# A change to a kernel

A Trainium2 kernel in raw Bass. Each change is traced through the code before it is run; then its result is given, and at the end why.

## The inputs

The reference program's inputs, by name, type and shape:

~~~text
x: float32 [2048, 256]
adj: int32 [2048, 2048]
L0_gnn_W: float32 [256, 256]
L1_gnn_W_nb: float32 [256, 256]
L1_gnn_b_nb: float32 [256]
L1_gnn_W_line: float32 [256, 256]
L1_gnn_b_line: float32 [256]
L2_gnn_W: float32 [256, 256]
L2_gnn_attn: float32 [512, 1]
L3_gnn_WQ: float32 [256, 256]
L3_gnn_WK: float32 [256, 256]
L3_gnn_WV: float32 [256, 256]
L3_gnn_we: float32 [1, 32]
L3_gnn_be: float32 [1]
~~~

## The kernel

This version passes the check below. Parts that the changes do not touch are left out, as marked.

~~~python
from contextlib import ExitStack
import numpy as np
import concourse.bass as bass
from concourse import mybir
ALU = mybir.AluOpType
ACT = mybir.ActivationFunctionType
F32 = mybir.dt.float32
F16 = mybir.dt.float16
BF16 = mybir.dt.bfloat16
F8 = mybir.dt.float8e4
U8 = mybir.dt.uint8
U16 = mybir.dt.uint16
# ... lines 13 to 16 left out
P = 128
N, D, H = 2048, 256, 8
DH = D // H
T = N // P
K = D // P
CH = 512
C = N // CH
TC = CH // P
# ... lines 25 to 27 left out
NEG = -(2.0 ** 120)
# ... lines 29 to 32 left out
UNIT_UP = 2.0 ** 13
E_UP = 2.0 ** 14
UNIT_DOWN = 0.5 / UNIT_UP ** 2
# ... lines 36 to 38 left out
W0, WNB, WLINE, W2, WQ, WK, WV, WS, WE = range(9)
# ... lines 40 to 45 left out
A_XB = A_UB + 4 * N
A_F = A_XB + 4 * N
A_X = A_F + 24576
# ... lines 49 to 51 left out
def adjacency_net(nc, x, adj, weights, attn, b_nb, b_line, we, be, out, stop):
    with ExitStack() as ctx:
        def sb(name, shape, dt):
            return ctx.enter_context(nc.sbuf_tensor(name, shape, dt))
        def sem(name):
            return ctx.enter_context(nc.semaphore(name))
        arena = sb("arena", [P, A_END], U8)
        SIZE = {F32: 4, F16: 2, BF16: 2, F8: 1, U8: 1, U16: 2, I32: 4, U32: 4}
        def at(offset, shape, dt):
            n = SIZE[dt]
            for s in shape:
                n *= s
            a = arena[:, offset:offset + n]
            if dt is not U8:
                a = a.bitcast(dt)
            if len(shape) == 2:
                a = a.rearrange("p (a b) -> p a b", a=shape[0])
            if len(shape) == 3:
                a = a.rearrange("p (a b c) -> p a b c", a=shape[0], b=shape[1])
            if len(shape) == 4:
                a = a.rearrange("p (a b c d) -> p a b c d", a=shape[0], b=shape[1], c=shape[2])
            return a
# ... lines 74 to 77 left out
        xs = at(A_X, [T, D], F32)
# ... lines 79 to 101 left out
        cols = sb("cols", [P, 8, T], F32)
        s12 = sb("s12", [P, T, 2], F32)
        tiny = sb("tiny", [P, 16], F32)
        wmax, wpow, wup, kG, kL, kI = (wsc[:, i, :] for i in range(6))
        veps, std, r2, nbias, nsq, ucol, acol, bcol = (cols[:, i, :] for i in range(8))
        psum = ctx.enter_context(nc.psum_tensor("psum", [P, 8, CH], F32))
# ... lines 108 to 113 left out
        def stage_end(eng, k):
            eng.drain().then_inc(barrier_sem, 1)
            eng.wait_ge(barrier_sem, 5 * k)
# ... lines 117 to 129 left out
        def load_sync(sp):
            with sp.Fori(0, T // 4) as i:
                for b in range(4):
                    sp.wait_ge(bb_ok, i * 4 + b + 1)
                    sp.dma_start(adjb[b], adj_t[:, bass.ds(i * 4 + b, 1), :]).then_inc(adj_ld[b], 16)
            sp.dma_start(xs, x_t).then_inc(x_ld, 16)
        def load_weights(eng):
            for i, w in enumerate(weights):
                eng.dma_start(wraw[:, i], w.rearrange("(k p) o -> p k o", p=P)).then_inc(w_ld, 16)
            a = attn.rearrange("(a d) o -> (o a) d", a=2)
            for i in range(2):
                eng.dma_start(ab[:, i], a[i].partition_broadcast(P)).then_inc(w_ld, 16)
            for i in range(4):
                eng.dma_start(wec[DH * i:DH * i + DH, :], we.rearrange("o d -> d o")).then_inc(w_ld, 16)
            eng.dma_start(bec[:], be.partition_broadcast(P)).then_inc(w_ld, 16)
        def keep_tile(eng, copy, i, b):
            n = i * 4 + b
            eng.wait_ge(bb_ok, n + 5)
            eng.sem_inc(gate if b % 2 == 0 else gate_pool, 1)
            copy(no_edge[:, bass.ds(n, 1), :].rearrange("p a j -> p (a j)"), bb[b % 2]).then_inc(m_ok[b % 2], 1)
        def load_pool(pool):
# ... lines 151 to 158 left out
            nc.gpsimd.tensor_scalar(off_diag[:], ident32[:], -1.0, 1.0, ALU.mult, ALU.add).then_inc(consts_ok, 1)
# ... lines 160 to 164 left out
            pool.sem_inc(m_ok[1], 1)
# ... lines 166 to 168 left out
        def load_tensor(pe):
            pe.wait_ge(consts_ok, 3)
            pe.sem_inc(tp_ok, 2)
# ... lines 172 to 178 left out
        def load_scalar(act):
            load_weights(act)
            act.sem_inc(mt_ok, 2)
            act.sem_inc(m_ok[0], 1)
            def copy(dst, src):
                return act.activation(dst, src, ACT.Copy)
            with act.Fori(0, T // 4) as i:
                for b in range(4):
# ... lines 187 to 189 left out
                    act.sem_inc(gate, 1)
# ... lines 191 to 193 left out
        def load_vector(dve):
# ... lines 195 to 210 left out
            dve.sem_inc(bb_ok, 4)
# ... lines 212 to 245 left out
            dve.wait_ge(consts_ok, 6 + H)
# ... lines 247 to 251 left out
        class Front:
            def __init__(self, name):
# ... lines 254 to 259 left out
                self.post_a = sem(name + "_post_act")
                self.post_v = sem(name + "_post_dve")
                self.a0, self.std_ok = sem(name + "_a"), sem(name + "_std")
            def vector(self, dve):
                dve.wait_ge(x_ld, 16)
                for t in range(T):
                    dve.bn_stats(st6[:, t], xs[:, t]).then_inc(self.stats, 1)
# ... lines 267 to 270 left out
                dve.tensor_scalar(veps, mv[:, :, 1], EPS, None, ALU.add).then_inc(self.stats, 1)
                dve.wait_ge(self.std_ok, 1)
                dve.reciprocal(nsq, std).then_inc(self.stats, 1)
# ... lines 274 to 292 left out
            def scalar(self, act):
# ... lines 294 to 296 left out
                def relu(g):
                    if g >= 2:
                        act.wait_ge(self.split_ok, 2 * (g - 1))
                    for t in range(TC):
                        i = TC * g + t
                        act.activation(h32[g % 2][:, t], xs[:, i], ACT.Relu, scale=r2[:, i:i + 1],
                                       bias=nbias[:, i:i + 1]).then_inc(self.h_ok, 1)
                def turn(g):
# ... lines 305 to 307 left out
                    act.activation(hT[g % 2].rearrange("p a b c -> p (a b c)"), tp(g % 2), ACT.Copy
# ... lines 309 to 321 left out
            def tensor(self, pe):
                def turn(g):
# ... lines 324 to 326 left out
                    for hl in range(2):
                        for k in range(K):
                            for t in range(TC):
                                c = ((hl * K + k) * TC + t) * P
                                last = pe.transpose(tp(g % 2)[:, c:c + P], hn[g % 2][:, hl, t, P * k:P * k + P],
# ... lines 332 to 345 left out
        def product(pe, dst, lhs, rhs):
            n = 0
            for a, b in TERMS:
                for k in range(K):
                    last = pe.matmul(dst, lhs(a, k), rhs(b, k), start=(n == 0), stop=(n == len(TERMS) * K - 1))
                    n += 1
            return last
        def lin_bank(t):
            return psum[:, 4 + t, :]
        def linear_rows(w, n, front):
            def linear(pe, g):
# ... lines 357 to 363 stand in the diff
                return last
            return linear
        gf = at(A_UB, [T, D], F32)
        WhnT = at(A_R3, [2, K, N], F16)
        u_b = at(A_UB, [N], F32)
        whn32 = [at(A_F + 4096 * b, [TC, D], F32) for b in range(2)]
        whn = [at(A_F + 8192 + 4096 * b, [2, TC, D], F16) for b in range(2)]
        junk = at(A_F + 18432, [D], F32)
        l0b_v, l0b_a, l0b_t = sem("l0_unit_rows"), sem("l0_unit_kept"), sem("l0_unit_turned")
        l0n, l0n_a, l0u = sem("l0_norms"), sem("l0_sqrt"), sem("l0_u")
        l0u_a = sem("l0_u_kept")
        def l0_post_act(act, g):
            f = fronts[0]
            act.wait_ge(f.lin_ok, g + 1)
            act.activation(gf[:, TC * g:TC * g + TC], psum[:, 4:8, 0:D], ACT.Copy, scale=G_DOWN).then_inc(f.post_a, 1)
        def l0_post_dve(dve, g):
            f = fronts[0]
            dve.wait_ge(f.post_a, g + 1)
            i = TC * g
            dve.tensor_copy(G[:, i:i + TC, 0, 0:D], gf[:, i:i + TC]).then_inc(f.post_v, 1)
            dve.wait_ge(f.post_v, 2 * g + 1)
            dve.tensor_tensor(G[:, i:i + TC, 1, 0:D], gf[:, i:i + TC], G[:, i:i + TC, 0, 0:D], ALU.subtract
                              ).then_inc(f.post_v, 1)
        def l0_unit_vector(dve):
            for t in range(T):
                dve.wait_ge(l0n, t) if t else None
                dve.tensor_tensor_reduce(junk, gf[:, t], gf[:, t], 1.0, 0.0, ALU.mult, ALU.add, nsq[:, t:t + 1]
# ... lines 391 to 393 left out
            dve.tensor_scalar(tiny[:, 2:3], kG[:, W0:W0 + 1].bitcast(I32), 2.0 ** -23, -127.0, ALU.mult, ALU.add
                              ).then_inc(l0n, 1)
            dve.wait_ge(l0n_a, 2)
            dve.reciprocal(ucol, std).then_inc(l0n, 1)
            dve.wait_ge(l0n, T + 3)
            dve.tensor_scalar(tiny[:, 3:4], tiny[:, 2:3], LN2 / 2, None, ALU.mult).then_inc(l0n, 1)
            dve.wait_ge(l0n, T + 4)
            dve.tensor_scalar(acol, bcol, 0.25, tiny[:, 3:4], ALU.mult, ALU.add).then_inc(l0n, 1)
            dve.wait_ge(l0n, T + 5)
            dve.tensor_scalar(bcol, acol, -0.5 * float(np.log(L0_EPS)), None, ALU.add).then_inc(l0n, 1)
            for g in range(C):
# ... lines 405 to 414 left out
                dve.tensor_tensor(whn[b][:, 1], whn32[b], whn[b][:, 0], ALU.subtract).then_inc(l0b_v, 1)
                dve.wait_ge(l0b_v, 6 * g + 6)
        def l0_unit_tensor(pe):
            for g in range(C):
# ... lines 419 to 421 left out
                for hl in range(2):
                    for k in range(K):
                        for t in range(TC):
                            c = ((hl * K + k) * TC + t) * P
                            last = pe.transpose(tp(g % 2)[:, c:c + P], whn[g % 2][:, hl, t, P * k:P * k + P],
                                                ident16[:])
                last.then_inc(l0b_t, 1)
            for g in range(C):
                if g == 0:
                    pe.wait_ge(fronts[0].post_a, C)
                for t in range(TC):
                    i = TC * g + t
                    last = pe.matmul(psum[:, 4 + g, P * t:P * t + P], acol[:, i:i + 1].to_broadcast([P, P]), ident32[:],
                                     start=True, stop=True)
                last.then_inc(l0u, 1)
        def l0_unit_scalar(act):
            act.wait_ge(l0n, T + 1)
            act.activation(std, veps, ACT.Sqrt).then_inc(l0n_a, 1)
            act.activation(bcol, veps, ACT.Ln).then_inc(l0n_a, 1)
            for g in range(C):
                act.wait_ge(l0b_t, g + 1)
                act.activation(WhnT[:, :, :, CH * g:CH * g + CH], tp(g % 2).rearrange("p (a b c) -> p a b c", a=2, b=K),
                               ACT.Copy).then_inc(l0b_a, 1)
            for g in range(C):
                act.wait_ge(l0u, g + 1)
                act.wait_ge(l0b_v, 6 * C)
                act.activation(u_b[:, CH * g:CH * g + CH], psum[:, 4 + g, :], ACT.Copy).then_inc(l0u_a, 1)
# ... lines 449 to 458 stand in the diff
                self.den = sem(name + "_den")
                self.rec = sem(name + "_rec")
                self.sim = sem(name + "_sim")
                self.num = sem(name + "_num")
                self.hi = sem(name + "_hi")
                self.lo = sem(name + "_lo")
                self.summed = sem(name + "_summed")
                self.taken = sem(name + "_taken")
                self.ep = sem(name + "_epilogue")
# ... lines 468 to 481 stand in the diff
            last.then_inc(A.summed, 1)
        def l0_tensor(pe):
            A = A0
            pe.sem_inc(A.scores, 3)
            pe.sem_inc(A.summed, 3)
            with pe.Fori(0, C) as c:
                def scores(j):
                    pe.wait_ge(A.sim, c * T + j + 1)
                    dst = psum[:, S_BANK[j % 3], :]
                    pe.matmul(dst, ident[:], no_edge_T[:, j, bass.ds(c * CH, CH)], start=True, stop=False)
                    m = 0
                    for a, b in TERMS:
                        for k in range(K):
                            m += 1
                            last = pe.matmul(dst, WhnT[:, a, k, P * j:P * j + P], WhnT[:, b, k, bass.ds(c * CH, CH)],
                                             start=False, stop=(m == 3 * K))
# ... lines 498 to 500 left out
                for j in range(T):
                    if j + 2 < T:
                        scores(j + 2)
                    av_step(pe, A, c, j)
        def l0_scalar(act):
            A = A0
            act.sem_inc(A.den, 3)
            act.sem_inc(A.num, 3)
            act.sem_inc(A.hi, 3)
            with act.Fori(0, C) as c:
                def den_(j):
                    act.wait_ge(A.sim, c * T + j + 2)
                    act.sem_inc(gate, 1)
                    act.activation(den[j % 2], u_b[:, bass.ds(c * CH, CH)], ACT.Tanh, bias=bcol[:, j:j + 1]
                                   ).then_inc(A.den, 1)
                den_(0)
                den_(1)
                for j in range(T):
                    n = c * T + j
                    act.wait_ge(A.sim, n + 4)
# ... lines 521 to 527 stand in the diff
            A = A0
            dve.sem_inc(A.sim, 3)
            dve.sem_inc(A.lo, 3)
            dve.sem_inc(A.taken, 1)
            dve.sem_inc(A.ep, 1)
            with dve.Fori(0, C) as c:
# ... lines 534 to 540 stand in the diff
                    dve.wait_ge(A.den, n + 4)
                    dve.wait_ge(A.scores, n + 4)
                    dve.wait_ge(A.hi, n + 2)
                    dve.scalar_tensor_tensor(sim[j % 2], den[j % 2], ABOVE_ONE, psum[:, S_BANK[j % 3], :],
                                             ALU.add, ALU.mult).then_inc(A.sim, 1)
                    if j >= 1:
                        lo_(j - 1)
                lo_(T - 1)
                dve.wait_ge(A.summed, c * T + T + 3)
                for t in range(TC):
                    o = psum[:, t, :]
                    k0 = 3 * t
                    dve.wait_ge(A.ep, c * 12 + k0 + 1)
                    dve.reciprocal(tiny[:, 0:1], o[:, D:D + 1]).then_inc(A.ep, 1)
                    dve.wait_ge(A.ep, c * 12 + k0 + 2)
                    dve.tensor_scalar(tiny[:, 1:2], tiny[:, 0:1], kG[:, W0:W0 + 1], None, ALU.mult).then_inc(A.ep, 1)
                    dve.wait_ge(A.ep, c * 12 + k0 + 3)
                    x_i = xs[:, bass.ds(c * TC + t, 1), :].rearrange("p a d -> p (a d)")
                    last = dve.scalar_tensor_tensor(x_i, o[:, 0:D], tiny[:, 1:2], x_i, ALU.mult, ALU.add
                                                    ).then_inc(A.ep, 1)
                dve.wait_ge(A.ep, c * 12 + 13)
                dve.sem_inc(A.taken, 1)
        class Spread:
            def __init__(self, name, bank):
                self.bank, self.out, self.kept = bank, sem(name + "_out"), sem(name + "_kept")
            def tensor(self, pe, col):
                for g in range(C):
                    for t in range(TC):
                        last = pe.matmul(psum[:, self.bank + g, P * t:P * t + P],
                                         col(TC * g + t).to_broadcast([P, P]), ident32[:], start=True, stop=True)
                    last.then_inc(self.out, 1)
            def scalar(self, act, dst):
                for g in range(C):
                    act.wait_ge(self.out, g + 1)
                    act.activation(dst[:, CH * g:CH * g + CH], psum[:, self.bank + g, :], ACT.Copy
                                   ).then_inc(self.kept, 1)
        gfb = [at(A_UB + 4096 * b, [TC, D], F32) for b in range(2)]
        zline = at(A_XB, [TC, D], F32)
        b_rows = at(A_XB + 4096, [2, D], F32)
        z_t = at(A_XB + 6144, [D], F32)
        b_ld = sem("bias_loaded")
        def l1_load(sp):
            sp.dma_start(b_rows[:, 0], b_nb.partition_broadcast(P)).then_inc(b_ld, 16)
            sp.dma_start(b_rows[:, 1], b_line.partition_broadcast(P)).then_inc(b_ld, 16)
        def split_post_act(i):
            def post(act, g):
                f = fronts[i]
                act.wait_ge(f.lin_ok, g + 1)
                if g >= 2:
                    act.wait_ge(f.post_v, f.per_v * (g - 1))
                act.activation(gfb[g % 2], psum[:, 4:8, 0:D], ACT.Copy, scale=G_DOWN).then_inc(f.post_a, 1)
                if i == 2:
                    act.activation(s12[:, TC * g:TC * g + TC, :], psum[:, 4:8, D:D + 2], ACT.Identity,
                                   scale=kL[:, WS:WS + 1]).then_inc(f.post_a, 1)
            return post
        def split_post_dve(i):
# ... lines 597 to 618 stand in the diff
        keep = [at(A_R3 + 4096 * b, [N], BF16) for b in range(2)]
        keepT = [at(A_R3 + 8192 + 4096 * b, [T, P], BF16) for b in range(2)]
        cap = at(A_UB, [N], BF16)
        e_ok, run_ok, keep_ok = sem("l1_edges"), sem("l1_count"), sem("l1_keep")
        kt_ok, ktc_ok, agg_ok = sem("l1_keep_turned"), sem("l1_keepT"), sem("l1_summed")
        l1_c, l1_share, l1_out = sem("l1_consts"), sem("l1_share"), sem("l1_out")
        rate, some = ucol, std
        def need(eng, s, v):
            if not isinstance(v, int) or v > 0:
                eng.wait_ge(s, v)
        def has(n, delay):
            return not isinstance(n, int) or 0 <= n - delay < T
        def l1_steps(eng, step):
            for n in range(4):
                step(n, n % 2)
            with eng.Fori(2, T // 2) as i:
# ... lines 635 to 638 left out
        def l1_scalar(act):
            def step(n, b):
                if has(n, 0):
                    need(act, run_ok, n - 1)
                    act.sem_inc(gate, 1)
                    act.activation(edge[b], no_edge[:, bass.ds(n, 1), :].rearrange("p a j -> p (a j)"), ACT.Copy,
                                   scale=-1.0, bias=1.0).then_inc(e_ok, 1)
                if has(n, 1):
                    need(act, kt_ok, n)
                    need(act, agg_ok, n - 2)
                    act.activation(keepT[1 - b].rearrange("p j i -> p (j i)"), tp(1 - b, BF16), ACT.Copy
                                   ).then_inc(ktc_ok, 1)
            l1_steps(act, step)
        def l1_vector(dve):
            def step(n, b):
                total = run[b][:, N:N + 1]
                if has(n, 0):
# ... lines 656 to 658 left out
                    dve.tensor_tensor_scan(run[b][:, 1:N + 1], edge[b], cap, 0.0, ALU.add, ALU.min
                                           ).then_inc(run_ok, 1)
                if has(n, 3):
# ... lines 662 to 664 left out
                    dve.scalar_tensor_tensor(z_t, psum[:, 5 - b, 0:D], rate[:, bass.ds(n - 3, 1)], b_rows[:, 0],
                                             ALU.mult, ALU.add).then_inc(l1_out, 1)
                if has(n, 0):
                    need(dve, run_ok, n + 1)
                    dve.tensor_scalar(tiny[:, 0:1], total, 1.0, None, ALU.max).then_inc(l1_share, 1)
# ... lines 670 to 672 left out
                if has(n, 0):
                    need(dve, l1_share, n * 4 + 1)
                    dve.reciprocal(tiny[:, 1:2], tiny[:, 0:1]).then_inc(l1_share, 1)
                if has(n, 3):
                    x_i = xs[:, bass.ds(n - 3, 1), :].rearrange("p a d -> p (a d)")
# ... lines 678 to 680 left out
                if has(n, 0):
# ... lines 682 to 684 left out
                    dve.tensor_scalar(some[:, bass.ds(n, 1)], total, 1.0, None, ALU.min).then_inc(l1_share, 1)
# ... lines 686 to 698 left out
        def l1_tensor(pe):
            def step(n, b):
# ... lines 701 to 707 left out
                if has(n, 2):
                    need(pe, ktc_ok, n - 1)
                    need(pe, l1_out, n * 3 - 11)
                    for j in range(T):
                        for hl in range(2):
                            last = pe.matmul(psum[:, 4 + b, 0:D], keepT[b][:, j], G[:, j, hl, 0:D],
                                             start=(j == 0 and hl == 0), stop=(j == T - 1 and hl == 1))
                    last.then_inc(agg_ok, 1)
            l1_steps(pe, step)
        s2_b = at(A_UB, [N], F32)
        a_b = at(A_R3, [N], F32)
        b_b = at(A_R3 + 8192, [N], F32)
        colsum = at(A_XB, [D + 2], F32)
        mneg = [at(A_F + 4096 * b, [N], BF16) for b in range(2)]
        mjunk = [at(A_F + 8192 * (b + 1), [N], F32) for b in range(2)]
        mxcol, s2fifth, empty = nsq, r2, nbias
# ... lines 724 to 726 left out
        def l2_pre_vector(dve):
            dve.wait_ge(spread_s2.kept, C)
            for t in range(T):
# ... lines 730 to 732 left out
                dve.tensor_tensor_reduce(mjunk[t % 2], mneg[t % 2], s2_b, 1.0, 2 * NEG, ALU.add, ALU.max,
# ... lines 734 to 741 left out
            step(dve.tensor_tensor(acol, s1, mxcol, ALU.add))
            step(dve.scalar_tensor_tensor(bcol, acol, 0.2, acol, ALU.mult, ALU.max))
            step(dve.tensor_tensor(acol, s1, bcol, ALU.subtract))
            step(dve.scalar_tensor_tensor(bcol, s1, 0.2, bcol, ALU.mult, ALU.subtract))
            step(dve.tensor_scalar(empty, mxcol, 0.5 * NEG, None, ALU.is_lt))
            step(dve.tensor_scalar(s2fifth, s12[:, :, 1], 0.2, None, ALU.mult))
        def l2_pre_tensor(pe):
            spread_s2.tensor(pe, lambda i: s12[:, i, 1:2])
            for j in range(T):
                for hl in range(2):
                    last = pe.matmul(psum[:, 0, 0:D + 1], ones16[:], G[:, j, hl, 0:D + 1],
                                     start=(j == 0 and hl == 0), stop=(j == T - 1 and hl == 1))
            last.then_inc(cs_ok, 1)
            pe.wait_ge(spread_s2.kept, C)
# ... lines 756 to 759 left out
        def l2_pre_scalar(act):
            spread_s2.scalar(act, s2_b)
            for t in range(T):
                if t >= 2:
                    act.wait_ge(mx_ok, t - 1)
                act.activation(mneg[t % 2], no_edge[:, t], ACT.Copy, scale=NEG).then_inc(mneg_ok, 1)
            act.wait_ge(cs_ok, 1)
            act.activation(colsum[:, 0:D + 1], psum[:, 0, 0:D + 1], ACT.Copy).then_inc(csk_ok, 1)
            spread_a.scalar(act, a_b)
            spread_b.scalar(act, b_b)
# ... lines 770 to 783 stand in the diff
                    act.activation(den[j % 2], b_b[:, bass.ds(c * CH, CH)], ACT.Identity, bias=s2fifth[:, j:j + 1]
                                   ).then_inc(A.den, 1)
                fifth(0)
                fifth(1)
                for j in range(T):
                    n = c * T + j
                    act.wait_ge(A.sim, n + 4)
                    act.wait_ge(A.lo, n + 2)
# ... lines 792 to 814 stand in the diff
                    dve.wait_ge(A.den, n + 4)
                    dve.wait_ge(A.num, n + 2)
                    dve.scalar_tensor_tensor(sim[j % 2], a_b[:, bass.ds(c * CH, CH)], s12[:, j, 1:2], den[j % 2],
                                             ALU.add, ALU.max).then_inc(A.rec, 1)
                    dve.wait_ge(A.rec, n + 4)
                    dve.tensor_tensor(sim[j % 2], sim[j % 2],
                                      no_edge_T[:, j, bass.ds(c * CH, CH)], ALU.add
# ... lines 822 to 854 stand in the diff
        k4 = at(A_K4, [H, N], F16)
        q_lin = sem("f3_qk_linear")
        vf = zline
        def l3_linear(pe, g):
            f = fronts[3]
            if g >= 1:
                pe.wait_ge(f.post_a, 3 * g)
            for w, bank in ((wsq, 4), (wsk, 6)):
                for d in range(K):
                    last = product(pe, psum[:, bank + d, :], lambda hl, k: w[:, hl, k, P * d:P * d + P],
                                   lambda hl, k: hT[g % 2][:, hl, k])
            last.then_inc(q_lin, 1)
            pe.wait_ge(f.post_a, 3 * g + 1)
            for t in range(TC):
                last = product(pe, psum[:, 4 + t // 2, D * (t % 2):D * (t % 2) + D],
                               lambda hl, k: hT[g % 2][:, hl, k, P * t:P * t + P], lambda hl, k: wsv[:, hl, k])
            return last
        def l3_post_act(act, g):
            f = fronts[3]
            act.wait_ge(q_lin, g + 1)
            if g >= 1:
                act.wait_ge(f.post_v, 6 * g)
            act.activation(gfb[0].rearrange("p t d -> p (t d)"), psum[:, 4:6, :].rearrange("p a b -> p (a b)"),
                           ACT.Copy, scale=-G_DOWN).then_inc(f.post_a, 1)
            act.activation(gfb[1].rearrange("p t d -> p (t d)"), psum[:, 6:8, :].rearrange("p a b -> p (a b)"),
                           ACT.Identity, scale=sc[:, 5:6], bias=wec[:, 0:1]).then_inc(f.post_a, 1)
            act.wait_ge(f.lin_ok, g + 1)
            act.activation(vf.rearrange("p t d -> p (t d)"), psum[:, 4:6, :].rearrange("p a b -> p (a b)"),
                           ACT.Copy, scale=G_DOWN).then_inc(f.post_a, 1)
        def l3_post_dve(dve, g):
            f = fronts[3]
            r = TC * g
            for i, (src, dst) in enumerate((
                    (gfb[0].rearrange("p t d -> p (t d)").rearrange("p (a b) -> p a b", a=K),
                     lambda hl: q_c[:, :, hl, CH * g:CH * g + CH]),
                    (gfb[1].rearrange("p t d -> p (t d)").rearrange("p (a b) -> p a b", a=K),
                     lambda hl: k_c[:, :, hl, CH * g:CH * g + CH]),
                    (vf, lambda hl: G[:, r:r + TC, hl, 0:D]))):
                dve.wait_ge(f.post_a, 3 * g + i + 1)
                dve.tensor_copy(dst(0), src).then_inc(f.post_v, 1)
                dve.wait_ge(f.post_v, 6 * g + 2 * i + 1)
# ... lines 896 to 919 stand in the diff
        HB = 2 * CH
        SLOTS = [(0, 0)] + [s for h in range(1, H) for s in ((h, 0), (h - 1, 1))] + [(H - 1, 1)]
        FIRST, SECOND = ({h: SLOTS.index((h, q)) for h in range(H)} for q in range(2))
        m3 = [at(A_F + 8192 * b, [N], F32) for b in range(2)]
        hb = [at(A_F + 16384 + 4096 * b, [T, P], U16) for b in range(2)]
        bits = at(A_W, [N], U16)
        x_in = [at(A_W + 4096 + 1024 * b, [D], F32) for b in range(2)]
        res = [at(A_W + 6144 + 1024 * b, [D], F32) for b in range(2)]
        o_hi = at(A_W + 8192, [D], F32)
        ms = [at(o, [N], F32) for o in (A_X, A_X + 8192, A_W + 9216)]
        picks = [at(A_SG + 16384 * b, [H, N], F8) for b in range(2)]
# ... lines 931 to 936 left out
        row_min = sb("row_min", [P, 2, H], F32)
# ... lines 938 to 940 left out
        def steps(eng, step):
            step(0, 0, 0)
            step(1, 0, 1)
            with eng.Fori(1, T // 2 - 1) as i:
# ... lines 945 to 950 left out
        def l3_tensor(pe):
            def step(n, k, par):
                def scores(s):
                    h, q = SLOTS[s]
                    buf = (s + PS_OFF[par]) % 3
                    if isinstance(n, int) and n == 0 and q == 0 and h == H // 2:
                        pe.wait_ge(lay_late, 16 * 4)
# ... lines 958 to 962 left out
                    for c in range(2):
                        last = pe.matmul(psum[:, 2 * buf + c, :], q4[:, h, bass.ds(n * P, P)],
                                         k4[:, h, HB * q + CH * c:HB * q + CH * c + CH], start=True, stop=True)
                    last.then_inc(sc_ok, 1)
                def pack(g):
                    need(pe, sg_ok, n * 8)
                    need(pe, pe_ok, n * 4 - 4 + g)
                    pe.sem_inc(gate_t, 1)
                    for kb in range(TC):
                        for h in range(H):
                            j = TC * g + kb
                            c = P * kb
                            last = pe.matmul(psum[:, 6, c:c + P], picks[1 - par][:, h, P * j:P * j + P],
                                             head_bit[:, h], start=(h == 0), stop=(h == H - 1))
                    last.then_inc(pk_ok, 1)
                def values(d, h):
# ... lines 979 to 981 left out
                    for j in range(T):
                        last = pe.matmul(psum[:, 7, 64 * h:64 * h + 64], hb[h % 2][:, j].bitcast(F16),
                                         G[:, j, :, DH * h:DH * h + DH], start=(j == 0), stop=(j == T - 1))
                    last.then_inc(av_ok, 1)
                for s in range(16):
                    if has(n, 0):
                        scores(s)
                    for h in range(H):
                        if PE_VALUES[h] == 16 + s and has(n, 2):
                            values(2, h)
                    for g in range(C):
                        if PE_PACK[g] == s and has(n, 1):
                            pack(g)
# ... lines 995 to 1001 stand in the diff
        def l3_vector(dve):
            def step(n, k, par):
                def scan(s):
                    h, q = SLOTS[s]
                    buf = (s + PS_OFF[par]) % 3
                    need(dve, sc_ok, n * 16 + s + 1)
                    if q == 0:
                        if h >= 3:
# ... lines 1010 to 1017 left out
                    dve.sem_inc(gate_v, 1)
                    part = slice(HB * q, HB * q + HB)
                    dve.tensor_tensor_reduce(ms[ms_of(par, h)][:, part],
                                             psum[:, 2 * buf:2 * buf + 2, :].rearrange("p a b -> p (a b)"),
                                             m3[par][:, part], 1.0, -0.5 * NEG if q == 0 else row_min[:, 0, h:h + 1],
                                             ALU.add, ALU.min, row_min[:, q, h:h + 1]).then_inc(tt_ok, 1)
# ... lines 1024 to 1028 left out
                def take():
                    need(dve, oa_ok, n - 1)
                    lo = psum[:, 7, :].rearrange("p (h a d) -> p h a d", h=H, a=2)[:, :, 1, :]
                    dve.scalar_tensor_tensor(o_hi.rearrange("p (h d) -> p h d", h=H), lo, sc[:, 6:7],
                                             o_hi.rearrange("p (h d) -> p h d", h=H), ALU.mult, ALU.add
                                             ).then_inc(od_ok, 1)
                def add_x():
# ... lines 1036 to 1038 left out
                    dve.tensor_tensor(res[par], o_hi, x_in[par], ALU.add).then_inc(od_ok, 1)
                for s in range(16):
# ... lines 1041 to 1046 left out
                    for h in range(H):
# ... lines 1048 to 1051 left out
            dve.tensor_scalar(sc[:, 6:7], kG[:, WV:WV + 1], 1.0 / 16, None, ALU.mult).then_inc(l3c, 1)
            dve.tensor_scalar(sc[:, 7:8], bec[:], -1.0, None, ALU.mult).then_inc(l3c, 1)
            dve.wait_ge(l3c, 2)
            dve.sem_inc(od_ok, 4)
            steps(dve, step)
        l3c = sem("l3_const")
        def l3_scalar(act):
            def step(n, k, par):
                def sign(h):
# ... lines 1061 to 1063 left out
                    act.sem_inc(gate, 1)
                    act.activation(picks[par][:, h], ms[ms_of(par, h)], ACT.Sign, bias=row_min[:, 1, h:h + 1],
                                   scale=-1.0, saturate=False).then_inc(sg_ok, 1)
                def to_bits(g):
                    need(act, pk_ok, n * 4 - 4 + g + 1)
                    need(act, up_ok, n * 8 - 8)
                    act.activation(bits[:, CH * g:CH * g + CH], psum[:, 6, :], ACT.Copy, bias=float(2 ** H - 1)
                                   ).then_inc(pe_ok, 1)
                def mask(m):
                    if m > 1 or not isinstance(m, int):
                        act.wait_ge(tt_ok, m * 16 - 16)
                    act.sem_inc(gate, 1)
                    act.activation(m3[m % 2 if isinstance(m, int) else 1 - par],
                                   no_edge[:, bass.ds(m, 1), :].rearrange("p a j -> p (a j)"), ACT.Identity,
                                   scale=-NEG, bias=sc[:, 7:8]).then_inc(m3_ok, 1)
                if isinstance(n, int) and n == 0:
                    mask(0)
                for h in range(H):
# ... lines 1082 to 1085 left out
                    if h == 1 and has(n, 2):
                        need(act, av_ok, n * 8 - 8)
                        need(act, od_ok, n * 2 - 4 + 4)
                        hi = psum[:, 7, :].rearrange("p (h a d) -> p h a d", h=H, a=2)[:, :, 0, :]
                        act.activation(o_hi.rearrange("p (h d) -> p h d", h=H), hi, ACT.Identity, scale=sc[:, 6:7]
                                       ).then_inc(oa_ok, 1)
                    if h < 4 and has(n, 1):
                        to_bits(h)
            act.wait_ge(l3c, 2)
# ... lines 1095 to 1101 stand in the diff
            with sp.Fori(0, T // 2) as i:
                for par in range(2):
                    n = i * 2 + par
                    sp.wait_ge(od_ok, n * 2 + 2)
                    sp.dma_start(x_in[par], x_save[:, bass.ds(n, 1), :]).then_inc(xt_ld[par], 16)
                    sp.wait_ge(od_ok, n * 2 + 6)
                    sp.dma_start(out_t[:, bass.ds(n, 1), :], res[par]).then_inc(st_ok[par], 16)
            for s in st_ok:
                sp.wait_ge(s, 16 + 16 * (T // 2))
        fronts = {}
        def new_front(i, name, copies, adds_to_x, w, n, pa, pv, linear=None):
            f = Front(name)
            f.copies, f.adds_to_x = copies, adds_to_x
# ... lines 1115 to 1123 left out
        def finish_sync(sp):
            sp.dma_start(out_t, xs).then_inc(x_ld, 16)
            sp.wait_ge(x_ld, 32)
# ... lines 1127 to 1147 left out
        def run_stages(eng, name):
            for k, s in enumerate(stages):
                if name in s:
                    s[name](eng)
                stage_end(eng, k + 1)
        @block.sync
        def _(sp):
            run_stages(sp, "sync")
# ... lines 1156 to 1169 left out
def kernel(**inputs):
# ... lines 1171 to 1175 left out
    def given(name, array):
        arrays[name] = np.ascontiguousarray(array)
        return nc.dram_tensor(name, array.shape, mybir.dt.from_np(array.dtype), kind="ExternalInput").ap()
# ... lines 1179 to 1189 left out
~~~

## The check

Each version is built for the chip and then run in the instruction-level simulator with its race detector on. The run must end, and the outputs must be finite and agree with the reference within bounds. A version can fail by a data race, a semaphore race, a deadlock, NaN or inf, wrong values, a read of memory that it has not written, or a refusal by the build. The simulator fills memory that was never written with NaN and refuses most reads of bytes that still belong to an earlier tile. The race detector takes semaphore waits and drains, with what follows from them, as order. Queue order serves between TensorE's matmuls and transposes, except in the row-tile case below; on another engine it does not order a compute instruction's write after an earlier compute instruction's read, whatever the distance. It also counts as data races, when nothing orders them, two engines on one PSUM bank and 32-partition quadrant, reads included; two matmuls from different row tiles of one tiling mode into one bank and quadrant; and two Pool instructions in which different Q7 cores both read or both write the same 16 partitions, the cores being counted from each operand's start partition. A wait on an engine's compute instruction covers its earlier compute instructions. Most reads of SBUF or PSUM bytes last written under another tensor's name are refused, padding included.

## Change 1, to the kernel above

~~~diff
--- before.py
+++ after.py
@@ -357,7 +357,7 @@
                 if g >= 1:
                     pe.wait_ge(front().post_a, front().copies * g)
                     if front().adds_to_x:
-                        pe.wait_ge(front().post_v, front().adds_to_x * g)
+                        pe.wait_ge(front().post_v, 8 * g - 4)
                 for t in range(TC):
                     last = product(pe, lin_bank(t)[:, 0:n], lambda hl, k: hT[g % 2][:, hl, k, P * t:P * t + P],
                                    lambda hl, k: w[:, hl, k, 0:n])
@@ -449,10 +449,10 @@
         den = [at(A_F + 2048 * b, [CH], F32) for b in range(2)]
         sim = [at(A_F + 4096 + 2048 * b, [CH], F32) for b in range(2)]
         num = [at(A_F + 8192 + 2048 * b, [CH], F32) for b in range(2)]
-        num_hl = [at(A_F + 12288 + 2048 * b, [2, CH], F16) for b in range(3)]
-        el_tmp = at(A_F + 18432, [D + 2], F32)
-        el_tmp2 = at(A_F + 18432 + 1040, [D], F32)
-        el_tmp3 = at(A_F + 18432 + 2064, [D], F32)
+        num_hl = [at(A_F + 12288 + 2048 * b, [2, CH], F16) for b in range(4)]
+        el_tmp = at(A_F + 20480, [D + 2], F32)
+        el_tmp2 = at(A_F + 20480 + 1040, [D], F32)
+        el_tmp3 = at(A_F + 20480 + 2064, [D], F32)
         class Attention:
             def __init__(self, name):
                 self.scores = sem(name + "_scores")
@@ -468,14 +468,14 @@
                 self.ep_a = sem(name + "_elu")
         A0 = Attention("l0")
         S_BANK = (4, 5, 6)
-        def av_step(pe, A, c, j):
+        def av_step(pe, A, c, j, bank=0):
             n = c * T + j
             pe.wait_ge(A.lo, n + 4)
             if j == 0:
                 pe.wait_ge(A.taken, c + 1)
-            e = num_hl[j % 3]
+            e = num_hl[j % 4]
             for t in range(TC):
-                o = psum[:, t, 0:D + 1]
+                o = psum[:, bank + t, 0:D + 1]
                 pe.matmul(o, e[:, 0, P * t:P * t + P], G[:, j, 0, 0:D + 1], start=(j == 0), stop=False)
                 pe.matmul(o, e[:, 0, P * t:P * t + P], G[:, j, 1, 0:D + 1], start=False, stop=False)
                 last = pe.matmul(o, e[:, 1, P * t:P * t + P], G[:, j, 0, 0:D + 1], start=False, stop=(j == T - 1))
@@ -521,7 +521,7 @@
                     act.wait_ge(A.lo, n + 2)
                     act.activation(num[j % 2], sim[j % 2], ACT.Exp, scale=UNIT_DOWN).then_inc(A.num, 1)
                     act.wait_ge(A.summed, n + 1)
-                    act.activation(num_hl[j % 3][:, 0], sim[j % 2], ACT.Exp, scale=UNIT_DOWN).then_inc(A.hi, 1)
+                    act.activation(num_hl[j % 4][:, 0], sim[j % 2], ACT.Exp, scale=UNIT_DOWN).then_inc(A.hi, 1)
                     if j + 2 < T:
                         den_(j + 2)
         def l0_vector(dve):
@@ -534,7 +534,7 @@
                 def lo_(j):
                     n = c * T + j
                     dve.wait_ge(A.hi, n + 4)
-                    dve.tensor_tensor(num_hl[j % 3][:, 1], num[j % 2], num_hl[j % 3][:, 0], ALU.subtract
+                    dve.tensor_tensor(num_hl[j % 4][:, 1], num[j % 2], num_hl[j % 4][:, 0], ALU.subtract
                                       ).then_inc(A.lo, 1)
                 for j in range(T):
                     n = c * T + j
@@ -597,22 +597,24 @@
             def post(dve, g):
                 f = fronts[i]
                 n, r = f.per_v * g, TC * g
+                if i == 1:
+                    if g == 0:
+                        dve.wait_ge(b_ld, 32)
+                    dve.wait_ge(f.post_a, g + 1)
+                    for t in range(TC):
+                        dve.scalar_tensor_tensor(zline[:, t], psum[:, 4 + t, D:2 * D], kL[:, WLINE:WLINE + 1],
+                                                 b_rows[:, 1], ALU.mult, ALU.add).then_inc(f.post_v, 1)
+                    n += TC
                 dve.wait_ge(f.post_a, f.copies * g + 1)
                 dve.tensor_copy(G[:, r:r + TC, 0, 0:D], gfb[g % 2]).then_inc(f.post_v, 1)
                 dve.wait_ge(f.post_v, n + 1)
                 dve.tensor_tensor(G[:, r:r + TC, 1, 0:D], gfb[g % 2], G[:, r:r + TC, 0, 0:D], ALU.subtract
                                   ).then_inc(f.post_v, 1)
                 if i == 1:
-                    if g == 0:
-                        dve.wait_ge(b_ld, 32)
-                    for t in range(TC):
-                        dve.scalar_tensor_tensor(zline[:, t], psum[:, 4 + t, D:2 * D], kL[:, WLINE:WLINE + 1],
-                                                 b_rows[:, 1], ALU.mult, ALU.add).then_inc(f.post_v, 1)
-                    dve.wait_ge(f.post_v, n + 6)
                     dve.scalar_tensor_tensor(zline, zline, 0.01, zline, ALU.mult, ALU.max).then_inc(f.post_v, 1)
-                    dve.wait_ge(f.post_v, n + 7)
+                    dve.wait_ge(f.post_v, n + 3)
                     dve.tensor_tensor(xs[:, r:r + TC], xs[:, r:r + TC], zline, ALU.add).then_inc(f.post_v, 1)
-                    dve.wait_ge(f.post_v, n + 8)
+                    dve.wait_ge(f.post_v, n + 4)
             return post
         edge = [at(A_F + 4096 * b, [N], BF16) for b in range(2)]
         run = [at(A_F + 8192 + 4112 * b, [N + 2], BF16) for b in range(2)]
@@ -770,14 +772,15 @@
         A2 = Attention("l2")
         def l2_tensor(pe):
             pe.sem_inc(A2.summed, 3)
-            with pe.Fori(0, C) as c:
-                for j in range(T):
-                    av_step(pe, A2, c, j)
+            with pe.Fori(0, C // 2) as i:
+                for half in range(2):
+                    for j in range(T):
+                        av_step(pe, A2, i * 2 + half, j, 4 * half)
         def l2_scalar(act):
             A = A2
             for s in (A.den, A.num, A.hi):
                 act.sem_inc(s, 3)
-            with act.Fori(0, C) as c:
+            def chunk(c, half):
                 def fifth(j):
                     act.wait_ge(A.rec, c * T + j + 2)
                     act.sem_inc(gate, 1)
@@ -792,23 +795,64 @@
                     act.activation(num[j % 2], sim[j % 2], ACT.Exp).then_inc(A.num, 1)
                     act.wait_ge(A.num, n + 4)
                     act.wait_ge(A.summed, n + 1)
-                    act.activation(num_hl[j % 3][:, 0], num[j % 2], ACT.Copy, scale=E_UP).then_inc(A.hi, 1)
+                    act.activation(num_hl[j % 4][:, 0], num[j % 2], ACT.Copy, scale=E_UP).then_inc(A.hi, 1)
                     if j + 2 < T:
                         fifth(j + 2)
-                for t in range(TC):
-                    act.wait_ge(A.ep, c * 7 * TC + t * 7 + 7)
-                    act.activation(el_tmp3, el_tmp2, ACT.Exp).then_inc(A.ep_a, 1)
+                    if half >= 0 and j % 4 == 3:
+                        elu(c * TC - TC + j // 4)
+            def elu(i):
+                act.wait_ge(A.ep, i * 7 + 7)
+                act.activation(el_tmp3, el_tmp2, ACT.Exp).then_inc(A.ep_a, 1)
+            l2_chunks(act, chunk)
+            for t in range(TC):
+                elu(T - TC + t)
+        def l2_chunks(eng, chunk):
+            chunk(0, -1)
+            chunk(1, 1)
+            with eng.Fori(1, C // 2) as i:
+                chunk(i * 2, 0)
+                chunk(i * 2 + 1, 1)
         def l2_vector(dve):
             A = A2
             for s in (A.rec, A.sim, A.lo):
                 dve.sem_inc(s, 3)
-            dve.sem_inc(A.taken, 1)
+            dve.sem_inc(A.taken, 2)
             dve.sem_inc(A.ep, 2)
-            with dve.Fori(0, C) as c:
+            def finish(i, t, bank):
+                o = psum[:, bank + t, 0:D + 1]
+                k0 = i * 7 + 2
+                x_i = xs[:, bass.ds(i, 1), :].rearrange("p a d -> p (a d)")
+                def a():
+                    dve.wait_ge(A.ep, k0)
+                    dve.scalar_tensor_tensor(el_tmp[:, 0:D + 1], colsum[:, 0:D + 1], empty[:, bass.ds(i, 1)], o,
+                                             ALU.mult, ALU.add).then_inc(A.ep, 1)
+                    if t == TC - 1:
+                        dve.wait_ge(A.ep, k0 + 1)
+                        dve.sem_inc(A.taken, 1)
+                    dve.wait_ge(A.ep, k0 + 1)
+                    dve.reciprocal(tiny[:, 0:1], el_tmp[:, D:D + 1]).then_inc(A.ep, 1)
+                def b():
+                    dve.wait_ge(A.ep, k0 + 2)
+                    dve.tensor_scalar(tiny[:, 1:2], tiny[:, 0:1], kG[:, W2:W2 + 1], None, ALU.mult).then_inc(A.ep, 1)
+                    dve.wait_ge(A.ep, k0 + 3)
+                    dve.tensor_scalar(el_tmp[:, 0:D], el_tmp[:, 0:D], tiny[:, 1:2], None, ALU.mult
+                                      ).then_inc(A.ep, 1)
+                def c():
+                    dve.wait_ge(A.ep, k0 + 4)
+                    dve.tensor_scalar(el_tmp2, el_tmp[:, 0:D], 0.0, None, ALU.min).then_inc(A.ep, 1)
+                    dve.wait_ge(A.ep, k0 + 5)
+                    dve.scalar_tensor_tensor(el_tmp[:, 0:D], el_tmp[:, 0:D], 0.0, x_i, ALU.max, ALU.add
+                                             ).then_inc(A.ep, 1)
+                def d():
+                    dve.wait_ge(A.ep, k0 + 6)
+                    dve.wait_ge(A.ep_a, i + 1)
+                    dve.scalar_tensor_tensor(x_i, el_tmp3, -1.0, el_tmp[:, 0:D], ALU.add, ALU.add).then_inc(A.ep, 1)
+                return a, b, c, d
+            def chunk(c, half):
                 def lo_(j):
                     n = c * T + j
                     dve.wait_ge(A.hi, n + 4)
-                    dve.scalar_tensor_tensor(num_hl[j % 3][:, 1], num[j % 2], E_UP, num_hl[j % 3][:, 0], ALU.mult,
+                    dve.scalar_tensor_tensor(num_hl[j % 4][:, 1], num[j % 2], E_UP, num_hl[j % 4][:, 0], ALU.mult,
                                              ALU.subtract).then_inc(A.lo, 1)
                 for j in range(T):
                     n = c * T + j
@@ -822,33 +866,22 @@
                                       ).then_inc(A.sim, 1)
                     if j >= 1:
                         lo_(j - 1)
+                    if half >= 0:
+                        if j == 0:
+                            dve.wait_ge(A.summed, c * T + 3)
+                        parts = finish(c * TC - TC + j // 4, j // 4, 4 * (1 - half))
+                        if j % 4 < 3:
+                            if j % 4 == 0 and j:
+                                finish(c * TC - TC + j // 4 - 1, j // 4 - 1, 4 * (1 - half))[3]()
+                            parts[j % 4]()
                 lo_(T - 1)
-                dve.wait_ge(A.summed, c * T + T + 3)
-                for t in range(TC):
-                    o = psum[:, t, 0:D + 1]
-                    k0 = c * 7 * TC + t * 7 + 2
-                    i = c * TC + t
-                    dve.wait_ge(A.ep, k0)
-                    dve.scalar_tensor_tensor(el_tmp[:, 0:D + 1], colsum[:, 0:D + 1], empty[:, bass.ds(i, 1)], o,
-                                             ALU.mult, ALU.add).then_inc(A.ep, 1)
-                    dve.wait_ge(A.ep, k0 + 1)
-                    dve.reciprocal(tiny[:, 0:1], el_tmp[:, D:D + 1]).then_inc(A.ep, 1)
-                    dve.wait_ge(A.ep, k0 + 2)
-                    dve.tensor_scalar(tiny[:, 1:2], tiny[:, 0:1], kG[:, W2:W2 + 1], None, ALU.mult).then_inc(A.ep, 1)
-                    dve.wait_ge(A.ep, k0 + 3)
-                    dve.tensor_scalar(el_tmp[:, 0:D], el_tmp[:, 0:D], tiny[:, 1:2], None, ALU.mult
-                                      ).then_inc(A.ep, 1)
-                    dve.wait_ge(A.ep, k0 + 4)
-                    dve.tensor_scalar(el_tmp2, el_tmp[:, 0:D], 0.0, None, ALU.min).then_inc(A.ep, 1)
-                    dve.wait_ge(A.ep, k0 + 5)
-                    dve.scalar_tensor_tensor(el_tmp[:, 0:D], el_tmp[:, 0:D], 0.0, xs[:, bass.ds(i, 1), :].rearrange(
-                        "p a d -> p (a d)"), ALU.max, ALU.add).then_inc(A.ep, 1)
-                    dve.wait_ge(A.ep, k0 + 6)
-                    dve.wait_ge(A.ep_a, i + 1)
-                    dve.scalar_tensor_tensor(xs[:, bass.ds(i, 1), :].rearrange("p a d -> p (a d)"), el_tmp3, -1.0,
-                                             el_tmp[:, 0:D], ALU.add, ALU.add).then_inc(A.ep, 1)
-                dve.wait_ge(A.ep, c * 7 * TC + 7 * TC + 2)
-                dve.sem_inc(A.taken, 1)
+                if half >= 0:
+                    finish(c * TC - 1, TC - 1, 4 * (1 - half))[3]()
+            l2_chunks(dve, chunk)
+            dve.wait_ge(A.summed, C * T + 3)
+            for t in range(TC):
+                for part in finish(T - TC + t, t, 4):
+                    part()
         q_c = at(A_SG, [K, 2, N], F16)
         k_c = at(A_SG + 16384, [K, 2, N], F16)
         q4 = at(A_R3, [H, N], F16)
@@ -896,24 +929,24 @@
                 dve.tensor_tensor(dst(1), src, dst(0), ALU.subtract).then_inc(f.post_v, 1)
         x_save = nc.dram_tensor("x_save", (N, D), F32, kind="Internal").ap().rearrange("(t p) d -> p t d", p=P)
         lay_ld, lay_late, xs_ld = sem("l3_rows_laid"), sem("l3_rows_laid_late"), sem("l3_x_saved")
-        qk_dram = nc.dram_tensor("qk_rows", (2, K, 2, P, N), F16, kind="Internal").ap()
+        qk_dram = nc.dram_tensor("qk_rows", (2, 2, K * P, N), F16, kind="Internal").ap()
         qk_saved = sem("l3_qk_saved")
-        def rows_of_heads(eng, dst, which, k, r, hl, cols, done):
-            eng.dma_start(dst[DH * r:DH * r + DH, 4 * k:4 * k + 4, cols],
-                          qk_dram[which, k, hl, :, cols].rearrange("(h p) c -> p h c", p=DH)).then_inc(done, 16)
+        def rows_of_heads(eng, dst, which, h0, h1, r, hl, cols, done):
+            eng.dma_start(dst[DH * r:DH * r + DH, h0:h1, cols],
+                          qk_dram[which, hl, DH * h0:DH * h1, cols].rearrange("(h p) c -> p h c", p=DH)
+                          ).then_inc(done, 16)
         def l3_lay_sync(sp):
             for g in range(C):
                 cols = slice(CH * g, CH * g + CH)
                 for i, c in ((1, k_c), (0, q_c)):
                     sp.wait_ge(fronts[3].post_v, 6 * g + (2, 4)[i])
                     for k in range(K):
-                        sp.dma_start(qk_dram[i, k, :, :, cols].rearrange("l p c -> p l c"), c[:, k, :, cols]
+                        sp.dma_start(qk_dram[i, :, P * k:P * k + P, cols].rearrange("l p c -> p l c"), c[:, k, :, cols]
                                      ).then_inc(qk_saved, 16)
                 sp.wait_ge(qk_saved, 16 * 4 * (g + 1))
                 for r in range(4):
-                    rows_of_heads(sp, q4, 0, 0, r, r // 2, cols, lay_ld)
-                    for k in range(K):
-                        rows_of_heads(sp, k4, 1, k, r, r % 2, cols, lay_ld)
+                    rows_of_heads(sp, q4, 0, 0, H // 2, r, r // 2, cols, lay_ld)
+                    rows_of_heads(sp, k4, 1, 0, H, r, r % 2, cols, lay_ld)
                 if g == 0:
                     sp.dma_start(x_save, xs).then_inc(xs_ld, 16)
             sp.wait_ge(xs_ld, 16)
@@ -995,7 +1028,7 @@
                     for h in range(H):
                         if PE_VALUES[h] == s and has(n, 1):
                             values(1, h)
-            pe.wait_ge(lay_ld, 16 * 12 * C)
+            pe.wait_ge(lay_ld, 16 * 8 * C)
             steps(pe, step)
         PE_PACK, PE_VALUES = (4, 7, 9, 11), (14, 15, 16, 17, 18, 18, 19, 20)
         DVE_UNPACK, DVE_TAKE, ACT_MASK = (11, 12, 13, 14, 15, 15, 16, 17), 6, 5
@@ -1095,7 +1128,7 @@
             steps(act, step)
         def l3_sync(sp):
             for r in range(4):
-                rows_of_heads(sp, q4, 0, 1, r, r // 2, slice(0, N), lay_late)
+                rows_of_heads(sp, q4, 0, H // 2, H, r, r // 2, slice(0, N), lay_late)
             sp.wait_ge(lay_late, 16 * 4)
             for s in st_ok:
                 sp.sem_inc(s, 16)
~~~

### Trace

1. The diff, in order.
   - `linear`: the wait on `post_v` becomes `8 * g - 4`; PSUM banks 4-7.
   - `num_hl` goes from 3 to 4 slots of 2048 bytes; `el_tmp*` move up by 2048.
   - `av_step` gains `bank`, with slot `j % 4`; `l0_scalar` and `l0_vector` use `j % 4`.
   - `split_post_dve`, i == 1: the `zline` reads of PSUM move ahead of the G copies; counts are renumbered.
   - `l2_tensor`: chunk parity picks banks 0-3 or 4-7.
   - `l2_scalar`, `l2_vector`: chunks 0 and 1 are peeled; the epilogue of chunk c-1 is spread over chunk c; `taken` starts at 2.
   - `qk_dram` becomes (2, 2, K*P, N); `rows_of_heads` takes h0:h1; `lay_ld` total is 16*8*C.

2. Front 1 counts. Per group, `post_v` receives 4 (zline), 1 (copy), 1 (subtract), 1 (leaky), 1 (add) = 8, the same total as the old n+8. For g=1 PE waits 4, for g=3 it waits 20 = 16+4: exactly the four `zline` reads of group g-1. Does anything else still read banks 4-7 then? Only the ACT copy, covered by the retained `post_a` wait. That `adds_to_x` is nonzero for front 1 only is in left-out lines; among the printed split posts, only i == 1 adds to xs.

3. Order inside the post. With n = 8g+4, `wait_ge(f.post_v, n + 1)` means 8g+5: four zline writes and the copy have finished. The leaky op on `zline` comes after that wait, so its missing n+6 wait is replaced. The add waits n+3 = 8g+7, the leaky result. The last wait n+4 = 8g+8 lets group g+1 rewrite `zline`. Does DVE read a bank ACT is still reading? `dve.wait_ge(f.post_a, g + 1)` stands before the first read. `b_ld` is waited before `b_rows` is used. `gfb[g % 2]` is rewritten at g>=2 after 8(g-1), when group g-2 is complete.

4. Bytes. `num_hl[3]` covers A_F+18432 to 20480. `el_tmp` takes 1032 bytes from 20480, `el_tmp2` runs from 21520 to 22544, `el_tmp3` to 23568, below 24576 where A_X begins. `junk` shares the new slot, but `den`/`num_hl[0]` already overlay `whn32`/`whn[1]` of the same unit phase, so that phase is separated by a stage. `mjunk[1]` already covered the old `el_tmp`.

5. Slot reuse of `num_hl`. `summed` starts at 3; hi(n) waits n+1, so steps through n-3 are complete. The slot's last reader is n-4, and 16 is a multiple of 4, so this continues over chunk boundaries: hi(16) needs step 12 and gets through step 13. Step n-4 itself waited for lo(n-4), so DVE's accesses are ordered too. lo(n) waits hi n+4. The L0 loop has the same counts.

6. Other L2 buffers across the boundary, now that no end-of-chunk drain exists. At n=16: `fifth(0)` waits rec 18, so rec(14), the last reader of den[0], is complete. sim(16) waits num 18, so num(14) has read sim[0]. Exp(16) waits lo 18, so lo(14) has read num[0]; hi(14) also read it, and lo(14) had waited for that. All are covered by waits.

7. PSUM banks. PE chunk c waits `taken >= c+1`. With 2 initial, chunk 2 needs 3, meaning chunk 0 was taken. The increment follows `a()` of t=3 and `wait_ge(A.ep, k0 + 1)`, which covers all four `a()` reads. Banks: during chunk 1 (half 1) finish reads 4*(1-1)=0; chunk 2 (half 0) reads 4; chunk 3 reads 0; the tail reads 4 for chunk 3. These match `4 * half` of the writer and never meet the running chunk's banks. `wait_ge(A.summed, c * T + 3)` at j=0 means all 16c steps are done before the first read; the tail waits 67 = 64+3.

8. Epilogue counts. `ep` starts at 2, k0 = 7i+2. a adds to k0+2, b to k0+4, c to k0+6, d to k0+7. ACT `elu(i)` waits 7i+7 = k0+5, after the min wrote `el_tmp2`. d waits k0+6 and ep_a i+1. For i=0: 2, 4, 6, elu at 7, d ends at 9 = next k0. Could elu(i) overwrite `el_tmp3` under d(i-1)? It waits 7i+7, beyond 7i+2. Could c(i) overwrite `el_tmp2` under elu(i-1)? d(i-1) waited for ep_a. Each in-place `el_tmp` op has its predecessor's count before it, `tiny` likewise.

9. Coverage. In chunk c at j=0,1,2 come a,b,c of tile 4(c-1); at j=4 its d then a of the next; after lo_(15) comes d of tile 4c-1. Chunks 1, 2, 3 handle tiles 0-11, the tail 12-15. The Fori(1, 2) makes one trip with chunks 2 and 3.

10. Deadlock? DVE at j=4 needs elu, issued by ACT after j=3's hi and `fifth(5)`. hi(3) needs summed for step n-3 = 16c, whose lo was issued at DVE j=1 and whose `taken` was raised during chunk c-1 at j=12 (for chunk 1, it was given at the start). `fifth(5)` needs rec(3), issued at DVE j=3. elu needs c(), issued at DVE j=2. DVE's own j=4 work needs den(4) (ACT j=2), num(2) and hi(3), all before elu. At the end, elu after hi(15) needs c() from j=14, and d comes after lo_(15), whose hi(15) precedes elu. At chunk start, DVE waits for summed step 16c-1; PE needs lo_(15), already issued. In the tail, ACT runs elu(12..15) in the order DVE produces them. No cycle.

11. The DRAM relayout. Store: feature row P*k+p, plane hl, from `c[:, k, :, cols]`, shapes [128, 2, 512] both sides. Load: rows 32*h0 to 32*h1 as (h p), so head h is rows 32h..32h+31; the old k, 4k+h' gives row 128k+32h', identical. q4 early takes heads 0-3, late 4-7; k4 takes 0-7 at once. The SBUF destination steps partitions only in dim 0. `qk_saved` stays 4 DMAs per group with a wait on the full total. `lay_ld` gets 4*(1+1)=8 DMAs per group, so 16*8*4 = 512 is the complete total, and PE's wait equals it. Partial engine increments cannot satisfy it early. Late heads still wait 16*4 on `lay_late`.

12. Operand legality. New or altered DVE ops use one PSUM input (`o`, or `psum[:, 4+t, ...]`) and fp32 scalars; GpSimd is not involved. The Trainium skill's PSUM page says `first_mm` clears the whole bank; each `o` has its own bank (`bank + t`), so no group clears another's bits.

13. Weighing. The riskiest access is `a()` reading chunk c-1's banks while PE fills the other four and later returns; `A.summed` at c*T+3 and `A.taken` after k0+1 close it. Next is the earlier PE restart in front 1, closed by 8g-4. No fault remains in the printed lines; the forecast is that the version passes, with some doubt from left-out front and stage lines.

Verdict before the run: it passes the check (chance of passing: 90 in 100).

### Result

The version passed the check.

## Why change 1 passed

A near version failed with a data race:

~~~text
RaceCondition: Single-core race (core 0)
WRITE(arena) without proper synchronization with prior op READ(arena) which is PE instruction #3062, but this WRITE is only synchronized with PE instructions through #3048.
Prior Instruction I-6404 :  PE Matmult out=[dt.float32@psum_set:[[4096, 128], [1, 257]]] in=[dt.float16@arena_set+57150:[[103488, 128], [1, 257]], dt.float16@arena_set+79936:[[103488, 128], [1, 128]]] start_tensor_calc=False stop_tensor_calc=False tile_size=(128, 128) tile_position=(0, 0) 
[cut]
~~~

From that version to this one (the hunks that bear on the fault; 2 others are left out):

~~~diff
--- before.py
+++ after.py
@@ -450,8 +450,8 @@
         sim = [at(A_F + 4096 + 2048 * b, [CH], F32) for b in range(2)]
         num = [at(A_F + 8192 + 2048 * b, [CH], F32) for b in range(2)]
-        num_hl = [at(A_F + 12288 + 2048 * b, [2, CH], F16) for b in range(3)]
-        el_tmp = at(A_F + 18432, [D + 2], F32)
-        el_tmp2 = at(A_F + 18432 + 1040, [D], F32)
-        el_tmp3 = at(A_F + 18432 + 2064, [D], F32)
+        num_hl = [at(A_F + 12288 + 2048 * b, [2, CH], F16) for b in range(4)]
+        el_tmp = at(A_F + 20480, [D + 2], F32)
+        el_tmp2 = at(A_F + 20480 + 1040, [D], F32)
+        el_tmp3 = at(A_F + 20480 + 2064, [D], F32)
         class Attention:
             def __init__(self, name):
@@ -474,5 +474,5 @@
             if j == 0:
                 pe.wait_ge(A.taken, c + 1)
-            e = num_hl[j % 3]
+            e = num_hl[j % 4]
             for t in range(TC):
                 o = psum[:, bank + t, 0:D + 1]
@@ -796,5 +796,5 @@
                     act.wait_ge(A.num, n + 4)
                     act.wait_ge(A.summed, n + 1)
-                    act.activation(num_hl[j % 3][:, 0], num[j % 2], ACT.Copy, scale=E_UP).then_inc(A.hi, 1)
+                    act.activation(num_hl[j % 4][:, 0], num[j % 2], ACT.Copy, scale=E_UP).then_inc(A.hi, 1)
                     if j + 2 < T:
                         fifth(j + 2)
@@ -853,5 +853,5 @@
                     n = c * T + j
                     dve.wait_ge(A.hi, n + 4)
-                    dve.scalar_tensor_tensor(num_hl[j % 3][:, 1], num[j % 2], E_UP, num_hl[j % 3][:, 0], ALU.mult,
+                    dve.scalar_tensor_tensor(num_hl[j % 4][:, 1], num[j % 2], E_UP, num_hl[j % 4][:, 0], ALU.mult,
                                              ALU.subtract).then_inc(A.lo, 1)
                 for j in range(T):
~~~

The change removes the chunk-end line `dve.wait_ge(A.summed, c * T + T + 3)` from L2, so the ring of exponent tiles now runs straight across chunk boundaries. The new `dve.wait_ge(A.summed, c * T + 3)` comes at j=0 of the next chunk, but only after DVE has issued that step's `sim`, so it does not hold back ACT's write for n=16. `act.wait_ge(A.summed, n + 1)`, with 3 counts given at the start, proves only steps up to n-3. Four slots keep that safe, because 16 is a multiple of 4. At n=16, slot 0 was last read by step 12, and the wait covers steps through 13.

The near version kept `num_hl[j % 3]`. Since 15 % 3 = 0, step 15 reads slot 0 and step 16, with j=0 again, writes slot 0, while the wait still covers only step 13. Its message fits: a WRITE(arena) against a PE float16 Matmult READ, 3062 against a covered 3048, 14 PE instructions short. A step has 12 matmuls, so the unprotected reader is likely in step 15. The writer is likely ACT's `num_hl[j % 3][:, 0]`; the message does not name it.

In the kernel before the change, three slots survived the boundary because DVE waited for every step of the chunk before the next `sim`, and ACT's `A.sim` wait carried that on. L0 still has its chunk-end wait. The rule, that a rewrite of a slot that another engine reads must be ordered after the last read, by a wait or a drain with what follows from them, comes from the message and the stated check.

The trace in hindsight. The forecast was right. Step 5 decided it: hi(16) "needs step 12 and gets through step 13", and "16 is a multiple of 4". Recounted, 17 - 3 = 14 steps, 0 to 13, which is correct. The trace did not say that three slots would break at the boundary; step 6 notes only the lost chunk-end ordering. Step 2 rested on the left-out `adds_to_x` setting, and step 4 on the left-out stage list for the overlay of `junk` on the new slot. The pass settles both for the simulator, along with the cross-boundary counts of steps 6 to 10. A chip run is not run.

To carry over. When a change removes a per-chunk wait so that a slot ring runs on across chunks, check that the index restarting at each chunk stays in phase: the chunk length must be a multiple of the slot count, or the wait must cover the actual last reader at the boundary.
